# A change to a kernel

A Trainium2 kernel in raw Bass. Each change is traced through the code before it is run; then its result is given, and at the end why.

## The inputs

The reference program's inputs, by name, type and shape:

~~~text
x: float32 [16, 56, 128]
ctx_1024: float32 [16, 1500, 128]
mask_BxSxS2_ik1: int32 [16, 56, 1500]
g_xattn: float32 [2]
g_ffn: float32 [2]
L0_xattn_Wq: float32 [128, 128]
L0_xattn_bq: float32 [128]
L0_xattn_Wk: float32 [128, 128]
L0_xattn_bk: float32 [128]
L0_xattn_Wv: float32 [128, 128]
L0_xattn_bv: float32 [128]
L0_xattn_Wo: float32 [128, 128]
L0_xattn_bo: float32 [128]
L0_ffn_gate_w: float32 [128, 8]
L0_ffn_w1: float32 [8, 128, 512]
L0_ffn_b1: float32 [8, 512]
L0_ffn_w2: float32 [8, 512, 128]
L0_ffn_b2: float32 [8, 128]
L1_xattn_wq_kernel: float32 [128, 128]
L1_xattn_wq_bias: float32 [128]
L1_xattn_wk_kernel: float32 [128, 128]
L1_xattn_wk_bias: float32 [128]
L1_xattn_wv_kernel: float32 [128, 128]
L1_xattn_wv_bias: float32 [128]
L1_xattn_wo_kernel: float32 [128, 128]
L1_xattn_wo_bias: float32 [128]
L1_ffn_gate_W: float32 [128, 8]
L1_ffn_W1: float32 [8, 128, 64]
L1_ffn_b1: float32 [8, 64]
L1_ffn_W2: float32 [8, 64, 128]
L1_ffn_b2: float32 [8, 128]
L1_ffn_Ws1: float32 [128, 64]
L1_ffn_bs1: float32 [64]
L1_ffn_Ws2: float32 [64, 128]
L1_ffn_bs2: float32 [128]
L1_ffn_route_scale: float32 []
~~~

## The kernel

This version passes the check below. Parts that the changes do not touch are left out, as marked.

~~~python
from contextlib import ExitStack
import concourse.bass as bass
from concourse import mybir
ALU = mybir.AluOpType
ACT = mybir.ActivationFunctionType
AX = mybir.AxisListType
F32 = mybir.dt.float32
F16 = mybir.dt.float16
I32 = mybir.dt.int32
LAYERS = 2
B, S, D, S2 = 16, 56, 128, 1500
H = 16
HD = D // H
PAIRS = H // 2
PR = 2 * HD
G = B // 2
T = 2 * S
NB = LAYERS * B
KT, KP = 12, 125
CH, CW = 3, 500
KPC = CW // KP
MASK0 = 3 * PR
SHIFT0 = MASK0 + S
ROWS = SHIFT0 + 2
RING = 4
NMAX = CH * PAIRS
MAXES_PER_KT = NMAX // KT
E_LAG = 3
AV_LAG = E_LAG + 2
QK_SCALE = 4.0
EXP_SCALE = 1.0 / (QK_SCALE * QK_SCALE * float(HD) ** 0.5)
BIG = 32768.0
EPS = 1e-5
E0, F0C = 8, 4
E1, F1 = 8, 64
NE = 8
COLS = {}
# ... lines 38 to 41 left out
    COLS[_name] = (_at, _at + _n)
    _at += _n
NCOLS = _at
BO, GX, GF, RS, NBC = 0, 2 * D, 2 * D + 2, 2 * D + 4, 2 * D + 5
def has_k(s):
    return -1 <= s <= NB - 2
def has_v(s):
    return 0 <= s <= NB - 1
def has_m(s):
    return 0 <= s <= NB - 1
def has_q(s):
    return s % 2 == 1 and -1 <= s <= NB - 3
def has_a(s):
    return s % 2 == 1 and 3 <= s <= NB + 1
def has_f(s):
    return s % 2 == 0 and 4 <= s <= NB + 2
def has_end(s):
    return s % 2 == 1 and 5 <= s <= NB + 3
def is_batch(n):
    return 0 <= n < NB
def layer_of(n):
    return n // B
def tile_at(kt, lag):
    return (1, kt - lag) if kt >= lag else (2, kt - lag + KT)
def kv_uses(s):
    uses = []
    if has_k(s):
        uses += [(2, "k0", 1), (4, "k1", 1), (6, "k2", 1)]
    if has_v(s):
        uses += [(8, "v0", 1), (9, "v1", 1), (10, "v2", 1)]
    return uses
def fh_uses(s):
    uses = []
    if has_q(s):
        uses += [(6, "qT", 2), (7, "q", 1)]
    if has_a(s):
        uses += [(10, "h0", 1), (11, "h1", 1)]
    if has_f(s) and layer_of(s - 3) == 0:
        uses += [(e - 2, f"h{e}", 1) for e in range(2, 8)]
    return uses
def fy_uses(s):
    uses = []
    if has_m(s - 1):
# ... lines 85 to 87 left out
    if is_batch(s - 2):
        uses.append((5, "sum", 1))
    if has_a(s):
        uses += [(7, "y", 1), (9, "xT", 1), (10, "lg", 1)]
    if has_f(s):
        uses += [(2, "gT", 1)] + [(8 + i, f"y{i}", 1) for i in range(4)]
    return sorted(uses, key=lambda u: u[0])
def issued_before(uses, s, kt):
    if kt > 0:
        return [(0, u[1]) for u in uses(s) if u[0] == kt - 1]
    return [(1, u[1]) for u in uses(s - 1) if u[0] == KT - 1]
def experts_of(i):
    e = 4 * (i // 2) + i % 2
    return e, e + 2
def before(uses, s, freed=False):
    return sum(u[2] if freed else 1 for t in range(-1, s) for u in uses(t))
def upto(uses, s, name, freed=False):
    n = before(uses, s, freed)
    for u in uses(s):
        n += u[2] if freed else 1
        if u[1] == name:
            return n
    raise KeyError((s, name))
def links(s):
    n = 0
    if has_m(s - 1):
        n += 2
    if has_q(s):
        n += 2
    if is_batch(s - 2):
# ... lines 118 to 124 left out
    return n
def b_total(n):
    return 48 * min(n + 1, B) + 64 * max(0, n + 1 - B)
class Step:
    def __init__(self, s0, turn=None, turns=1):
        self.s, self.turn, self.turns = s0, turn, turns
    def at(self, f):
        v = f(self.s)
        if self.turn is None:
            return v
        d = f(self.s + 2) - v
        assert all(f(self.s + 2 * i) == v + i * d for i in range(self.turns))
        return v + self.turn * d if d else v
PEELED_AND_LOOPS = [-1, 0, 1, 2, 3, 4, (5, 5), 15, 16, 17, 18, 19, 20, (21, 4), 29, 30, 31, 32, 33, 34, 35]
def run_steps(eng, step):
    for item in PEELED_AND_LOOPS:
        if isinstance(item, tuple):
            s0, turns = item
            with eng.Fori(0, turns) as turn:
                step(Step(s0, turn, turns))
                step(Step(s0 + 1, turn, turns))
        else:
            step(Step(item))
def build(nc, x, ctxT, mask, wpack, bqrow, bcast, wo, bvc, w1_0, w2_0, b2_0, w1_1, w2_1, b2_1, ws2, bs1, out):
    with ExitStack() as ctx:
        def sb(name, shape, dt=F32):
            return ctx.enter_context(nc.sbuf_tensor(name, shape, dt))
        def ps(name, shape):
            return ctx.enter_context(nc.psum_tensor(name, shape, F32))
        def sem(name):
            return ctx.enter_context(nc.semaphore(name))
        W = sb("W", [128, NCOLS])
        def w(name):
            a, b = COLS[name]
            return W[:, a:b]
# ... lines 160 to 172 left out
        ident = sb("ident", [128, 128])
        ident16 = sb("ident16", [128, 128], F16)
        sel = sb("sel", [128, 128])
        rowmask = sb("rowmask", [128, 4])
        headmask = sb("headmask", [128, 2, 2, S])
        bvm = sb("bvm", [128, LAYERS, 2, 2, S])
        ones = sb("ones", [128, T])
        before_me = sb("before_me", [T, NE, NE])
        mhalf = sb("mhalf", [T, 1])
        pick = sb("pick", [S, H, S], F16)
        X = sb("X", [T, G * D])
        C = sb("C", [128, 2, S2])
        khi = sb("khi", [128, S2], F16)
        klo = sb("klo", [128, S2], F16)
        kop = sb("kop", [128, 2, PAIRS, S2], F16)
        qmax = sb("qmax", [128, 2, PAIRS, 2, S], F16)
        qexp = sb("qexp", [128, 2, PAIRS, 2, S], F16)
        V = sb("V", [128, 2, KT, PAIRS, 32])
        P = sb("P", [128, RING, PAIRS * T])
        maskin = sb("maskin", [T, S2], I32)
        maskop = sb("maskop", [T, S2], F16)
        shift_rows = maskin[0:1, :].bitcast(F16).rearrange("a (i n) -> a i n", i=2)
        masksink = sb("masksink", [T, S2], F16)
        masksum = sb("masksum", [T, 1])
        keep = sb("keep", [T, 1])
        stq, mvq = sb("stq", [T, 6]), sb("mvq", [T, 2])
        stf, mvf = sb("stf", [T, 6]), sb("mvf", [T, 2])
        veq, rsq, rkq = sb("veq", [T, 1]), sb("rsq", [T, 1]), sb("rkq", [T, 1])
        vef, rsf = sb("vef", [T, 1]), sb("rsf", [T, 1])
        xnq = sb("xnq", [T, D])
        xnqT = sb("xnqT", [128, T])
        keepT = sb("keepT", [1, T])
        qhi = sb("qhi", [128, T], F16)
        qlo = sb("qlo", [128, T], F16)
        mx = sb("mx", [T, 2, CH, PAIRS])
        m8 = sb("m8", [T, PAIRS])
        cc = sb("cc", [T, 2, PAIRS], F16)
        ct = sb("ct", [2 * PAIRS, T], F16)
        OM = sb("OM", [128, 2, 2 * T])
        rden = sb("rden", [128, 2 * T])
        ON0 = sb("ON0", [128, 2 * T])
        ON = sb("ON", [128, 2, 2, 2, S])
# ... lines 215 to 227 left out
        HR = sb("HR", [128, E0 * F0C, T])
# ... lines 229 to 236 left out
        c_in = [sem("c_in0"), sem("c_in1")]
        mask_in = sem("mask_in")
        init_p = sem("init_p")
        init_v = sem("init_v")
# ... lines 241 to 243 left out
        init_dma = sem("init_dma")
        kop_in = [sem(f"kop_in{c}") for c in range(CH)]
        qmax_in = sem("qmax_in")
        qexp_in = [sem("qexp_in0"), sem("qexp_in1")]
        shift_in = sem("shift_in")
        mask_done, masksum_done, keep_done = sem("mask_done"), sem("masksum_done"), sem("keep_done")
        khi_done = sem("khi_done")
        kv_ready, kv_free = sem("kv_ready"), sem("kv_free")
# ... lines 252 to 254 left out
        av_done, o_free = sem("av_done"), sem("o_free")
        fh_ready, fh_free = sem("fh_ready"), sem("fh_free")
        fy_ready, fy_free = sem("fy_ready"), sem("fy_free")
        statq_done, rstdq_done, xnq_done = sem("statq_done"), sem("rstdq_done"), sem("xnq_done")
        statf_done, rstdf_done, xnf_done = sem("statf_done"), sem("rstdf_done"), sem("xnf_done")
        on_done = sem("on_done")
        logit_done, gexp_done, gate_done = sem("logit_done"), sem("gexp_done"), sem("gate_done")
        gelu_done = sem("gelu_done")
        x_done = sem("x_done")
        dve_link, pool_link = sem("dve_link"), sem("pool_link")
        stored = sem("stored")
        passed = sem("passed")
        block = ctx.enter_context(nc.Block())
        def apart(eng):
            eng.sem_inc(passed, 1)
        def groups(f):
            return lambda s: sum(f(t) for t in range(-1, s))
        q_count, a_count, f_count = groups(has_q), groups(has_a), groups(has_f)
        def mask_count(s):
            return sum(has_q(t) and t + 1 >= B for t in range(-1, s))
        @block.sync
        def _(sp):
            sp.dma_start(W[:, :], wpack).then_inc(w_in, 16)
            sp.dma_start(C[:, 0, :], ctxT[0]).then_inc(c_in[0], 16)
            sp.dma_start(X[:, :].rearrange("t (g d) -> t g d", g=G),
                         x.rearrange("(g t) d -> t g d", g=G)).then_inc(x_in, 16)
            sp.dma_start(bq_row[:, :], bqrow).then_inc(w_in, 16)
            sp.dma_start(bc[:, :], bcast.partition_broadcast(128)).then_inc(w_in, 16)
            sp.wait_ge(init_v, 1)
            sp.wait_ge(init_p, 5)
            for b in range(2):
                sp.dma_start(kop[MASK0:SHIFT0, b, :, :],
                             maskop[0:S, :].unsqueeze(1).broadcast_to([S, PAIRS, S2])).then_inc(init_dma, 16)
                for i in range(2):
                    sp.dma_start(kop[SHIFT0 + i:SHIFT0 + i + 1, b, :, :],
                                 shift_rows[:, i:i + 1, :].broadcast_to([1, PAIRS, S2])).then_inc(init_dma, 16)
                sp.dma_start(qmax[MASK0:SHIFT0, b, :, :, :],
                             pick[:, :, :].rearrange("s (p j) q -> s p j q", j=2)).then_inc(init_dma, 16)
            def late_loads():
# ... lines 294 to 301 left out
                sp.dma_start(w2a[:, :, :, :], w2_0.rearrange("e (c f) d -> f e c d", c=F0C)).then_inc(f_in, 16)
                sp.dma_start(w1b[:, :, :], w1_1.rearrange("e d f -> d e f")).then_inc(f_in, 16)
                sp.dma_start(w2b[:, :, :], w2_1.rearrange("(c e) f d -> (e f) c d", e=2)).then_inc(f_in, 16)
                sp.dma_start(b2x[0:NE, 0, :], b2_0).then_inc(f_in, 16)
                sp.dma_start(b2x[:, 1, :], b2_1).then_inc(f_in, 16)
                sp.dma_start(ws2b[:, :], ws2).then_inc(f_in, 16)
                sp.dma_start(bs1b[:, :], bs1).then_inc(f_in, 16)
                sp.wait_ge(init_dma, 128)
                sp.dma_start(maskin[:, :], mask[0]).then_inc(mask_in, 16)
            def key_chunk(st, ahead, c):
                n, cols = st.s + ahead, slice(c * CW, (c + 1) * CW)
                dst = n % 2
                sp.wait_ge(kv_free, st.at(lambda s: upto(kv_uses, s + ahead - 1, f"k{c}", True)))
                apart(sp)
                if n >= 2:
                    sp.wait_ge(st_ready, st.at(lambda s: 2 * (KT * (s + ahead - 2) + KPC * (c + 1))))
                    apart(sp)
                if n >= B and c == 0 and n % 2 == 0:
                    sp.wait_ge(mask_done, st.at(lambda s: mask_count(s) + 1))
                    apart(sp)
                for row, part in ((0, khi), (PR, klo), (2 * PR, khi)):
                    sp.dma_start(kop[row:row + PR, dst, :, cols], part[:, cols]).then_inc(kop_in[c], 16)
                if n >= B:
                    half = S * (n % 2)
                    sp.dma_start(kop[MASK0:SHIFT0, dst, :, cols],
                                 maskop[half:half + S, cols].unsqueeze(1).broadcast_to([S, PAIRS, CW])
                                 ).then_inc(kop_in[c], 16)
            def step(st):
                s = st.s
                if has_m(s - 1):
                    sp.wait_ge(fy_free, st.at(lambda s: upto(fy_uses, s, "ct", True)))
                    apart(sp)
                    sp.dma_start(qexp[SHIFT0:ROWS, (s - 1) % 2, :, :, :].rearrange("r p j q -> r (p j q)"),
                                 ct[:, :]).then_inc(shift_in, 16)
                if has_k(s - 1):
                    key_chunk(st, 0, 2)
                if has_m(s):
                    if s == 0:
                        sp.wait_ge(init_dma, 128)
                    sp.wait_ge(qmax_in, st.at(lambda s: 96 * (s + 1)))
                    apart(sp)
                    if is_batch(s - 2):
                        sp.wait_ge(st_ready, st.at(lambda s: 2 * KT * (s - 1)))
                        apart(sp)
                    sp.dma_start(qexp[0:SHIFT0, s % 2, :, :, :], qmax[0:SHIFT0, s % 2, :, :, :]).then_inc(qexp_in[s % 2], 16)
                if s == 0:
                    late_loads()
                if has_k(s):
                    key_chunk(st, 1, 0)
                    if has_q(s):
                        sp.wait_ge(fh_free, st.at(lambda s: upto(fh_uses, s, "q", True)))
                        apart(sp)
                    if s >= 1:
                        sp.wait_ge(mx_ready, st.at(lambda s: NMAX * s))
                        apart(sp)
                        sp.wait_ge(qexp_in[(s - 1) % 2], st.at(lambda s: 16 * ((s - 1) // 2 + 1)))
                        apart(sp)
                    half = S * ((s + 1) % 2)
                    for row, part in ((0, qhi), (PR, qhi), (2 * PR, qlo)):
                        for j in range(2):
                            sp.dma_start(qmax[row + HD * j:row + HD * (j + 1), (s + 1) % 2, :, j, :],
                                         part[64 * j:64 * (j + 1), half:half + S]).then_inc(qmax_in, 16)
                if s % 2 == 0 and B <= s <= NB - 4:
                    group = st.at(lambda s: (s + 2 - B) // 2)
                    sp.wait_ge(mask_done, st.at(mask_count))
                    apart(sp)
                    src = mask[group] if isinstance(group, int) else mask[bass.ds(group, 1)].rearrange("a t k -> (a t) k")
                    sp.dma_start(maskin[:, :], src).then_inc(mask_in, 16)
                if has_k(s):
                    key_chunk(st, 1, 1)
                if 0 <= s <= NB - 3:
                    sp.wait_ge(kv_ready, st.at(lambda s: upto(kv_uses, s, "v2")))
                    apart(sp)
                    if st.turn is None:
                        src = ctxT[(s + 2) % B]
                    else:
                        src = ctxT[bass.ds(st.at(lambda s: s + 2 - (B if st.s >= B else 0)) & (B - 1), 1)].rearrange("a d k -> (a d) k")
                    sp.dma_start(C[:, s % 2, :], src).then_inc(c_in[s % 2], 16)
            run_steps(sp, step)
            sp.wait_ge(x_done, 2 * G)
            sp.dma_start(out.rearrange("(g t) d -> t g d", g=G),
                         X[:, :].rearrange("t (g d) -> t g d", g=G)).then_inc(stored, 16)
            sp.wait_ge(stored, 16)
        @block.gpsimd
        def _(pool):
            nc.gpsimd.memset(shift_rows[:, 0, :], -BIG).then_inc(init_p, 1)
            nc.gpsimd.memset(shift_rows[:, 1, :], -1.0).then_inc(init_p, 1)
            nc.gpsimd.memset(maskop[:, :], 0.0).then_inc(init_p, 1)
            nc.gpsimd.memset(pick[:, :, :], 0.0).then_inc(init_p, 1)
            pool.wait_ge(init_p, 4)
            nc.gpsimd.affine_select(out=pick[:, :, :], in_=pick[:, :, :], compare_op=ALU.not_equal, fill=BIG,
                                    base=0, pattern=[[0, H], [-1, S]], channel_multiplier=1).then_inc(init_p, 1)
            nc.gpsimd.memset(ident[:, :], 0.0).then_inc(init_p, 1)
            nc.gpsimd.memset(ident16[:, :], 0.0).then_inc(init_p, 1)
            nc.gpsimd.memset(sel[:, :], 0.0).then_inc(init_p, 1)
            nc.gpsimd.memset(before_me[:, :, :], 1.0).then_inc(init_p, 1)
            nc.gpsimd.memset(mhalf[:, :], -0.5).then_inc(init_p, 1)
            nc.gpsimd.memset(keep[:, :], 1.0).then_inc(init_p, 1)
            pool.wait_ge(init_p, 11)
            for m in (ident, ident16):
                nc.gpsimd.affine_select(out=m[:, :], in_=m[:, :], compare_op=ALU.not_equal, fill=1.0,
                                        base=0, pattern=[[-1, 128]], channel_multiplier=1).then_inc(init_p, 1)
            nc.gpsimd.affine_select(out=sel[:, :].rearrange("p (g i) -> p g i", g=4),
                                    in_=sel[:, :].rearrange("p (g i) -> p g i", g=4),
                                    compare_op=ALU.not_equal, fill=1.0, base=-PR,
                                    pattern=[[-32, 4], [0, 32]], channel_multiplier=1).then_inc(init_p, 1)
            nc.gpsimd.affine_select(out=before_me[:, :, :], in_=before_me[:, :, :], compare_op=ALU.is_gt, fill=0.0,
                                    base=0, pattern=[[1, NE], [-1, NE]], channel_multiplier=0).then_inc(init_p, 1)
            linked = [0]
            def link(ins):
                linked[0] += 1
                ins.then_inc(pool_link, 1)
            def pool_links(s):
                return sum(2 * has_q(t) + has_a(t) for t in range(-1, s))
            def step(st):
                s = st.s
                if has_q(s) and s + 1 >= B:
                    pool.wait_ge(mask_in, st.at(lambda s: 16 * (mask_count(s) + 1)))
                    apart(pool)
                    for c in range(CH):
                        pool.wait_ge(kop_in[c], st.at(b_total))
                        apart(pool)
                    if s + 1 > B:
                        pool.wait_ge(masksum_done, st.at(mask_count))
                        apart(pool)
                    nc.gpsimd.tensor_scalar(maskop[:, :], maskin[:, :], 0, -BIG, ALU.is_equal, ALU.mult
                                            ).then_inc(mask_done, 1)
                if has_q(s):
                    pool.wait_ge(statq_done, st.at(lambda s: q_count(s) + 1))
                    apart(pool)
                    nc.gpsimd.tensor_scalar(veq[:, :], mvq[:, 1:2], EPS, None, ALU.add).then_inc(pool_link, 1)
                    pool.wait_ge(pool_link, st.at(lambda s: pool_links(s) + 1))
                    nc.gpsimd.tensor_tensor(rsq[:, :], veq[:, :], mhalf[:, :], ALU.pow).then_inc(pool_link, 1)
                    pool.wait_ge(pool_link, st.at(lambda s: pool_links(s) + 2))
                    if s + 1 >= B:
                        pool.wait_ge(keep_done, st.at(lambda s: mask_count(s) + 1))
                    nc.gpsimd.tensor_tensor(rkq[:, :], rsq[:, :], keep[:, :], ALU.mult).then_inc(rstdq_done, 1)
                if has_a(s):
                    n = 2 * has_q(s) + 1
                    pool.wait_ge(statf_done, st.at(lambda s: a_count(s) + 1))
                    apart(pool)
                    nc.gpsimd.tensor_scalar(vef[:, :], mvf[:, 1:2], EPS, None, ALU.add).then_inc(pool_link, 1)
                    pool.wait_ge(pool_link, st.at(lambda s: pool_links(s) + n))
                    nc.gpsimd.tensor_tensor(rsf[:, :], vef[:, :], mhalf[:, :], ALU.pow).then_inc(rstdf_done, 1)
            run_steps(pool, step)
        @block.scalar
        def _(act):
            act.wait_ge(w_in, 48)
            nc.scalar.activation(gains[:, :], bc[:, GX:GX + 4], ACT.Tanh).then_inc(init_a, 1)
            act.wait_ge(init_v, 7)
            def exps(st, kt):
                back, tile = tile_at(kt, E_LAG)
                if not is_batch(st.s - back):
                    return
                slot = tile % RING
                for h in range(2):
                    act.wait_ge(st_ready, st.at(lambda s: 2 * (KT * (s - back) + tile) + h + 1))
                    if h == 0 and (st.s > back or tile >= RING):
                        act.wait_ge(av_done, st.at(lambda s: KT * (s - back) + tile - RING + 1))
                    nc.scalar.activation(P[0:KP, slot, h * 4 * T:(h + 1) * 4 * T], pST[0:KP, h, 0:4 * T], ACT.Exp,
                                         scale=EXP_SCALE).then_inc(exp_done, 1)
            def step(st):
                s = st.s
                for kt in range(KT):
                    exps(st, kt)
                    for use in [u[1] for u in kv_uses(s) if u[0] == kt]:
                        c = int(use[1])
                        act.wait_ge(kv_ready, st.at(lambda s: upto(kv_uses, s, use)))
                        if use[0] == "k":
                            if s >= 0:
                                act.wait_ge(kop_in[c], st.at(b_total))
                            nc.scalar.activation(khi[:, c * CW:(c + 1) * CW], pKV[:, 0:CW], ACT.Identity,
                                                 bias=w(f"bk{layer_of(s + 1)}"), scale=1.0).then_inc(khi_done, 1)
                        else:
                            if s >= 2:
                                act.wait_ge(av_done, st.at(lambda s: KT * (s - 1)))
                            nc.scalar.activation(
                                V[0:KP, s % 2, 4 * c:4 * c + 4, :, 0:PR].rearrange("k t p i -> k (t p) i"),
                                pKV[0:KP, :].rearrange("k (m i) -> k m i", i=PR), ACT.Copy).then_inc(kv_free, 1)
                    if kt == 4 and has_q(s) and s + 1 >= B:
                        act.wait_ge(mask_done, st.at(lambda s: mask_count(s) + 1))
                        nc.scalar.activation(masksink[:, :], maskop[:, :], ACT.Copy, accum_out=masksum[:, :]
                                             ).then_inc(masksum_done, 1)
                    if kt == 11 and has_a(s):
                        act.wait_ge(logit_done, st.at(lambda s: a_count(s) + 1))
                        if layer_of(s - 2) == 0:
                            nc.scalar.activation(ge[:, :], lg[:, :], ACT.Exp, bias=lneg[:, :], scale=1.0,
                                                 accum_out=gse[:, :]).then_inc(gexp_done, 1)
                        else:
                            nc.scalar.activation(ge[:, :], lg[:, :], ACT.Exp, scale=-1.0).then_inc(gexp_done, 1)
                    if kt == 7 and has_f(s):
                        act.wait_ge(fh_free, st.at(lambda s: before(fh_uses, s + 1, True)))
                        if layer_of(s - 3) == 0:
                            nc.scalar.activation(HR[:, :, :], HR[:, :, :], ACT.Gelu).then_inc(gelu_done, 2)
                        else:
                            nc.scalar.activation(HR[:, 0:4, :], HR[:, 0:4, :], ACT.Gelu).then_inc(gelu_done, 1)
                            nc.scalar.activation(HR[0:F1, 4, :], HR[0:F1, 4, :], ACT.Gelu).then_inc(gelu_done, 1)
            run_steps(act, step)
        @block.vector
        def _(dve):
            nc.vector.memset(qmax[:, :, :, :, :].rearrange("p b r j q -> p (b r j q)"), 0.0).then_inc(init_v, 1)
            dve.wait_ge(w_in, 48)
            for l in range(LAYERS):
                a = COLS[f"wq{l}"][0]
                nc.vector.tensor_scalar(W[:, a:a + 2 * D], W[:, a:a + 2 * D], QK_SCALE, None, ALU.mult).then_inc(init_v, 1)
            a = COLS["bk0"][0]
            nc.vector.tensor_scalar(W[:, a:a + 2], W[:, a:a + 2], QK_SCALE, None, ALU.mult).then_inc(init_v, 1)
            nc.vector.tensor_scalar(bq_row[:, :], bq_row[:, :], QK_SCALE, None, ALU.mult).then_inc(init_v, 1)
            Vf = V[:, :, :, :, :].rearrange("k b t p i -> k (b t p) i")
            nc.vector.memset(Vf[:, :, PR:PR + 1], 1.0).then_inc(init_v, 1)
# ... lines 512 to 517 left out
            def late_constants():
# ... lines 519 to 526 left out
                for j in range(2):
                    for l in range(LAYERS):
                        for r in range(2):
                            nc.vector.tensor_scalar(bvm[:, l, r, j, :], ones[:, 0:S], rowmask[:, j:j + 1],
                                                    bvE[:, l, r:r + 1], ALU.mult, ALU.mult).then_inc(init_l, 1)
                    nc.vector.tensor_scalar(headmask[:, :, j, :], ones[:, :].rearrange("p (r q) -> p r q", r=2),
                                            rowmask[:, j:j + 1], rowmask[:, 2:3], ALU.mult, ALU.add).then_inc(init_l, 1)
                for l in range(LAYERS):
                    nc.vector.tensor_scalar(tbo[:, l, :], bc[0:T, BO + l * D:BO + (l + 1) * D], gains[0:T, l:l + 1], None,
                                            ALU.mult).then_inc(init_l, 1)
                dve.wait_ge(init_l, 17)
                dve.wait_ge(f_in, 16 * 8)
            def links_before(s):
                return sum(links(t) for t in range(-1, s))
            def step(st):
                s = st.s
                linked = [0]
                def link(ins, alone=False):
                    linked[0] += 1
                    k = linked[0]
                    ins.then_inc(dve_link, 1)
                    dve.wait_ge(dve_link, st.at(lambda s: links_before(s) + k))
                    if alone:
                        apart(dve)
                def xg(f):
                    v = st.at(lambda s: D * (f(s) % G))
                    return X[:, bass.ds(v, D)] if st.turn is not None else X[:, v:v + D]
                def ready(sem_, uses, back, name):
                    dve.wait_ge(sem_, st.at(lambda s: upto(uses, s - back, name)))
                def freed(sem_, uses, back, name):
                    dve.wait_ge(sem_, st.at(lambda s: upto(uses, s - back, name, True)))
                def low_parts(back, use):
                    c, n = int(use[1]), s - back + 1
                    dve.wait_ge(khi_done, st.at(lambda s: CH * (s - back + 1) + c + 1))
                    nc.vector.scalar_tensor_tensor(
                        out=klo[:, c * CW:(c + 1) * CW], in0=pKV[:, 0:CW], scalar=w(f"bk{layer_of(n)}"),
                        in1=khi[:, c * CW:(c + 1) * CW], op0=ALU.add, op1=ALU.subtract).then_inc(kv_free, 1)
                def hidden(back, use):
# ... lines 565 to 575 left out
                    else:
                        nc.vector.tensor_scalar(HR[0:F1, 4, :], pFH[0:F1, 0:T], bs1b[:, 0:1], None, ALU.add
                                                ).then_inc(fh_free, 1)
                def from_fh(back, use):
                    if use == "qT":
                        ready(fh_ready, fh_uses, back, use)
                        nc.vector.tensor_copy(xnqT[:, :], pFH[:, 0:T]).then_inc(fh_free, 1)
                        nc.vector.tensor_copy(keepT[:, :], pFH[0:1, 128:128 + T]).then_inc(fh_free, 1)
                    elif use == "q":
                        ready(fh_ready, fh_uses, back, use)
                        if s > 0:
                            dve.wait_ge(qmax_in, st.at(lambda s: 96 * (s + 1)))
                        link(nc.vector.tensor_copy(qhi[:, :], pFH[:, 0:T]))
                        nc.vector.tensor_tensor(qlo[:, :], pFH[:, 0:T], qhi[:, :], ALU.subtract).then_inc(fh_free, 1)
                    else:
                        hidden(back, use)
                def from_fy(back, use):
                    ready(fy_ready, fy_uses, back, use)
                    l = layer_of(s - back - 2)
                    if use == "ct":
                        if s > 1:
                            dve.wait_ge(shift_in, st.at(lambda s: 16 * (s - 1)))
                        nc.vector.tensor_copy(ct[:, :], pFY[0:2 * PAIRS, 0:T // 2].bitcast(F16)).then_inc(fy_free, 1)
                    elif use == "sum":
                        nc.vector.reciprocal(rden[:, :], pFY[:, 0:2 * T]).then_inc(fy_free, 1)
                        freed(fy_free, fy_uses, back, use)
                        link(nc.vector.tensor_tensor(ON0[:, :], OM[:, s % 2, :], rden[:, :], ALU.mult))
                        nc.vector.tensor_tensor(ON[:, :, :, s % 2, :].rearrange("p r j q -> p (r j) q"),
                                                ON0[:, :].rearrange("p (n q) -> p n q", q=S),
                                                bvm[:, l, :, :, :].rearrange("p r j q -> p (r j) q"),
                                                ALU.add).then_inc(on_done, 1)
                    elif use == "y":
                        nc.vector.scalar_tensor_tensor(out=XF0[:, :], in0=pFY[0:T, 0:D], scalar=gains[0:T, l:l + 1],
                                                       in1=xg(lambda s: (s - 3) // 2), op0=ALU.mult, op1=ALU.add
                                                       ).then_inc(fy_free, 1)
                        freed(fy_free, fy_uses, back, use)
                        link(nc.vector.tensor_tensor(XF[:, :], XF0[:, :], tbo[:, l, :], ALU.add))
                        link(nc.vector.bn_stats(stf[:, :], XF[:, :]), alone=True)
                        nc.vector.bn_aggr(mvf[:, :], stf[:, :]).then_inc(statf_done, 1)
                    elif use == "xT":
                        nc.vector.tensor_copy(xnfT[:, :], pFY[:, 0:T]).then_inc(fy_free, 1)
                    elif use == "lg":
                        nc.vector.tensor_copy(lg[:, :], pFY[0:T, 0:NE]).then_inc(fy_free, 1)
                        freed(fy_free, fy_uses, back, use)
                        if l == 0:
                            link(nc.vector.tensor_reduce(lmax[:, :], lg[:, :], AX.X, ALU.max))
                        nc.vector.tensor_scalar(lneg[:, :], lmax[:, :] if l == 0 else lg[:, 0:1], -1.0, None,
                                                ALU.mult).then_inc(logit_done, 1)
                    elif use == "gT":
                        nc.vector.tensor_copy(gateT[:, :], pFY[0:NE + 1, 0:T]).then_inc(fy_free, 1)
                    elif use == "yb":
                        l = layer_of(s - 4)
                        nc.vector.tensor_tensor(acc[:, 0, :], pFY[0:T, 0:D], acc[:, 1, :], ALU.add).then_inc(fy_free, 1)
                        freed(fy_free, fy_uses, back, use)
                        nc.vector.scalar_tensor_tensor(out=xg(lambda s: (s - 5) // 2), in0=acc[:, 0, :],
                                                       scalar=gains[0:T, 2 + l:3 + l], in1=XF[:, :],
                                                       op0=ALU.mult, op1=ALU.add).then_inc(x_done, 1)
                    else:
                        for j, e in enumerate(experts_of(int(use[1]))):
                            y = pFY[0:T, j * D:(j + 1) * D]
                            if e == 0:
                                ins = nc.vector.tensor_scalar(acc[:, 0, :], y, gate[:, 0:1], None, ALU.mult)
                            else:
                                ins = nc.vector.scalar_tensor_tensor(out=acc[:, j, :], in0=y, scalar=gate[:, e:e + 1],
                                                                     in1=acc[:, 1 - j, :], op0=ALU.mult, op1=ALU.add)
                            if j:
                                ins.then_inc(fy_free, 1)
                                freed(fy_free, fy_uses, back, use)
                            else:
                                link(ins)
                def shares():
                    dve.wait_ge(gexp_done, st.at(lambda s: a_count(s)))
                    if layer_of(s - 3) == 0:
                        link(nc.vector.reciprocal(g1[:, 0:1], gse[:, :]))
                        link(nc.vector.tensor_scalar(gp[:, :], ge[:, :], g1[:, 0:1], None, ALU.mult))
                    else:
                        link(nc.vector.tensor_scalar(g1[:, :], ge[:, :], 1.0, None, ALU.add))
                        link(nc.vector.reciprocal(g2[:, :], g1[:, :]))
                        link(nc.vector.tensor_scalar(gp[:, :], g2[:, :], bc[0:T, RS:RS + 1], None, ALU.mult))
                    pj = gp[:, :].unsqueeze(1).broadcast_to([T, NE, NE])
                    pe_ = gp[:, :].unsqueeze(2).broadcast_to([T, NE, NE])
                    nc.vector.tensor_tensor(ggt[:, :, :], pj, pe_, ALU.is_gt)
                    link(nc.vector.tensor_tensor(geq[:, :, :], pj, pe_, ALU.is_equal))
                    link(nc.vector.tensor_tensor(gel[:, :, :], geq[:, :, :], before_me[:, :, :], ALU.mult))
                    link(nc.vector.tensor_tensor(grk[:, :, :], gel[:, :, :], ggt[:, :, :], ALU.add))
                    link(nc.vector.tensor_reduce(rank[:, :], grk[:, :, :], AX.X, ALU.add))
                    link(nc.vector.scalar_tensor_tensor(out=gsp[:, :], in0=rank[:, :], scalar=1.5, in1=gp[:, :],
                                                        op0=ALU.is_lt, op1=ALU.mult))
                    link(nc.vector.tensor_reduce(gden[:, :], gsp[:, :], AX.X, ALU.add))
                    link(nc.vector.reciprocal(grd[:, :], gden[:, :]))
                    nc.vector.tensor_scalar(gate[:, 0:NE], gsp[:, :], grd[:, :], None, ALU.mult).then_inc(gate_done, 1)
                if s == 1:
                    late_constants()
                for kt in range(KT):
                    if kt == 0 and has_m(s - 1):
                        dve.wait_ge(max_done, st.at(lambda s: NMAX * s))
                        link(nc.vector.tensor_reduce(m8[:, :], mx[:, (s - 1) % 2, :, :].rearrange("t c p -> t p c"), AX.X, ALU.max))
                        if s > 1:
                            dve.wait_ge(fy_ready, st.at(lambda s: upto(fy_uses, s - 1, "ct")))
                        link(nc.vector.tensor_scalar(cc[:, 0, :], m8[:, :], 1.0 / BIG, None, ALU.mult))
                        nc.vector.scalar_tensor_tensor(out=cc[:, 1, :], in0=cc[:, 0, :], scalar=-BIG, in1=m8[:, :],
                                                       op0=ALU.mult, op1=ALU.add).then_inc(cc_ready, 1)
                    if kt == AV_LAG and is_batch(s - 2):
                        dve.wait_ge(av_done, st.at(lambda s: KT * (s - 1)))
                        nc.vector.tensor_tensor(OM[:, s % 2, :], pO[:, 0:2 * T],
                                                headmask[:, :, :, :].rearrange("p r j q -> p (r j q)"),
                                                ALU.mult).then_inc(o_free, 1)
                    if has_m(s):
                        m = MAXES_PER_KT * kt
                        dve.wait_ge(mx_ready, st.at(lambda s: NMAX * s + m + 1))
                        nc.vector.tensor_reduce(mx[:, s % 2, m // PAIRS, m % PAIRS:m % PAIRS + 1],
                                                pMX[0:T, 0, 0:CW], AX.X, ALU.max).then_inc(max_done, 1)
                    if has_a(s) and kt == 9:
                        dve.wait_ge(rstdf_done, st.at(lambda s: a_count(s) + 1))
                        nc.vector.tensor_scalar(xnf[:, :], XF[:, :], mvf[:, 0:1], rsf[:, :],
                                                ALU.subtract, ALU.mult).then_inc(xnf_done, 1)
                    for back, use in issued_before(kv_uses, s, kt):
                        if use[0] == "k":
                            low_parts(back, use)
                    for back, use in issued_before(fy_uses, s, kt):
                        from_fy(back, use)
                    for back, use in issued_before(fh_uses, s, kt):
                        from_fh(back, use)
                    if has_m(s):
                        m = MAXES_PER_KT * kt + 1
                        dve.wait_ge(mx_ready, st.at(lambda s: NMAX * s + m + 1))
                        nc.vector.tensor_reduce(mx[:, s % 2, m // PAIRS, m % PAIRS:m % PAIRS + 1],
                                                pMX[0:T, 1, 0:CW], AX.X, ALU.max).then_inc(max_done, 1)
                    if has_f(s) and kt == 0:
                        shares()
                    if has_q(s) and kt == 1:
                        if s + 1 >= B:
                            dve.wait_ge(x_done, st.at(lambda s: (s + 1 - B) // 2 + 1))
                        link(nc.vector.bn_stats(stq[:, :], xg(lambda s: (s + 1) // 2)), alone=True)
                        nc.vector.bn_aggr(mvq[:, :], stq[:, :]).then_inc(statq_done, 1)
                    if has_q(s) and s + 1 >= B and kt == 5:
                        dve.wait_ge(masksum_done, st.at(lambda s: mask_count(s) + 1))
                        nc.vector.tensor_scalar(keep[:, :], masksum[:, :], -BIG * (S2 - 0.5), None, ALU.is_gt
                                                ).then_inc(keep_done, 1)
                    if has_q(s) and kt == 6:
                        dve.wait_ge(rstdq_done, st.at(lambda s: q_count(s) + 1))
                        nc.vector.tensor_scalar(xnq[:, :], xg(lambda s: (s + 1) // 2), mvq[:, 0:1], rkq[:, :],
                                                ALU.subtract, ALU.mult).then_inc(xnq_done, 1)
                assert linked[0] == links(s), (s, linked[0], links(s))
            run_steps(dve, step)
        @block.tensor
        def _(pe):
            pe.wait_ge(init_v, 5)
            pe.wait_ge(init_p, 15)
            def score_half(st, kt, h):
# ... lines 726 to 728 left out
                b = (st.s - back) % 2
                if tile == 0 and h == 0:
                    pe.wait_ge(qexp_in[b], st.at(lambda s: 16 * ((s - back) // 2 + 1)))
                    pe.wait_ge(shift_in, st.at(lambda s: 16 * (s - back + 1)))
                if st.s > back or tile > 0:
                    pe.wait_ge(exp_done, st.at(lambda s: 2 * (KT * (s - back) + tile) + h - 1))
                for i in range(4):
# ... lines 736 to 741 left out
            def weigh(st, kt):
# ... lines 743 to 750 left out
                for r in range(2):
                    pe.wait_ge(exp_done, st.at(lambda s: 2 * (KT * (s - back) + tile) + r + 1))
                    for g in range(4):
                        p = 4 * r + g
                        mm = nc.tensor.matmul(pO[32 * g:32 * (g + 1), r * T:(r + 1) * T],
                                              V[0:KP, b, tile, p, :], P[0:KP, tile % RING, p * T:(p + 1) * T],
                                              start=(tile == 0 and r == 0), stop=(tile == KT - 1), skip_group_check=True)
                mm.then_inc(av_done, 1)
            def max_scores(st, m):
# ... lines 760 to 764 left out
                if p == 0:
                    pe.wait_ge(kop_in[c], st.at(b_total))
                if st.s > 0 or m > 1:
                    pe.wait_ge(max_done, st.at(lambda s: NMAX * s + m - 1))
                nc.tensor.matmul(pMX[0:T, m % 2, 0:CW],
# ... lines 770 to 777 left out
                def free(sem_, uses, name):
                    first = before(uses, s) == 0 and uses(s)[0][1] == name
                    if not first:
                        def n(s):
                            u = [x for x in uses(s) if x[1] == name][0]
                            return upto(uses, s, name, True) - u[2]
                        pe.wait_ge(sem_, st.at(n))
# ... lines 785 to 881 left out
def kernel(**inputs):
# ... lines 883 to 885 left out
    def arr(name):
        return np.asarray(inputs[name])
    def pairs_last(a):
        return a.reshape(a.shape[:-1] + (PAIRS, PR)).swapaxes(-1, -2).reshape(a.shape)
# ... lines 890 to 916 left out
    for name, a in arrays.items():
        a = np.ascontiguousarray(a)
        given[f"in_{name}"] = a
        args.append(nc.dram_tensor(f"in_{name}", a.shape, mybir.dt.from_np(a.dtype), kind="ExternalInput").ap())
    args.append(nc.dram_tensor("out_0", (B * S, D), F32, kind="ExternalOutput").ap())
# ... lines 922 to 925 left out
~~~

## The check

Each version is built for the chip and then run in the instruction-level simulator with its race detector on. The run must end, and the outputs must be finite and agree with the reference within bounds. A version can fail by a data race, a semaphore race, a deadlock, NaN or inf, wrong values, a read of memory that it has not written, or a refusal by the build. The simulator fills memory that was never written with NaN and refuses most reads of bytes that still belong to an earlier tile. The race detector takes semaphore waits and drains, with what follows from them, as order. Queue order serves between TensorE's matmuls and transposes, except in the row-tile case below; on another engine it does not order a compute instruction's write after an earlier compute instruction's read, whatever the distance. It also counts as data races, when nothing orders them, two engines on one PSUM bank and 32-partition quadrant, reads included; two matmuls from different row tiles of one tiling mode into one bank and quadrant; and two Pool instructions in which different Q7 cores both read or both write the same 16 partitions, the cores being counted from each operand's start partition. A wait on an engine's compute instruction covers its earlier compute instructions. Most reads of SBUF or PSUM bytes last written under another tensor's name are refused, padding included.

## Change 1, to the kernel above

~~~diff
--- before.py
+++ after.py
@@ -57,6 +57,8 @@
     return s % 2 == 0 and 4 <= s <= NB + 2
 def has_end(s):
     return s % 2 == 1 and 5 <= s <= NB + 3
+def has_mask(s):
+    return s == 4 or s % 2 == 0 and B <= s <= NB - 4
 def is_batch(n):
     return 0 <= n < NB
 def layer_of(n):
@@ -192,7 +194,7 @@
         maskin = sb("maskin", [T, S2], I32)
         maskop = sb("maskop", [T, S2], F16)
         shift_rows = maskin[0:1, :].bitcast(F16).rearrange("a (i n) -> a i n", i=2)
-        masksink = sb("masksink", [T, S2], F16)
+        maskraw = sb("maskraw", [T, S2], F16)
         masksum = sb("masksum", [T, 1])
         keep = sb("keep", [T, 1])
         stq, mvq = sb("stq", [T, 6]), sb("mvq", [T, 2])
@@ -270,8 +272,8 @@
         def groups(f):
             return lambda s: sum(f(t) for t in range(-1, s))
         q_count, a_count, f_count = groups(has_q), groups(has_a), groups(has_f)
-        def mask_count(s):
-            return sum(has_q(t) and t + 1 >= B for t in range(-1, s))
+        mask_count = groups(lambda t: has_q(t) and t + 1 >= B)
+        maskraw_count = groups(has_mask)
         @block.sync
         def _(sp):
             sp.dma_start(W[:, :], wpack).then_inc(w_in, 16)
@@ -317,7 +319,7 @@
                     sp.wait_ge(st_ready, st.at(lambda s: 2 * (KT * (s + ahead - 2) + KPC * (c + 1))))
                     apart(sp)
                 if n >= B and c == 0 and n % 2 == 0:
-                    sp.wait_ge(mask_done, st.at(lambda s: mask_count(s) + 1))
+                    sp.wait_ge(masksum_done, st.at(lambda s: (s + ahead - B) // 2 + 1))
                     apart(sp)
                 for row, part in ((0, khi), (PR, klo), (2 * PR, khi)):
                     sp.dma_start(kop[row:row + PR, dst, :, cols], part[:, cols]).then_inc(kop_in[c], 16)
@@ -361,9 +363,9 @@
                         for j in range(2):
                             sp.dma_start(qmax[row + HD * j:row + HD * (j + 1), (s + 1) % 2, :, j, :],
                                          part[64 * j:64 * (j + 1), half:half + S]).then_inc(qmax_in, 16)
-                if s % 2 == 0 and B <= s <= NB - 4:
-                    group = st.at(lambda s: (s + 2 - B) // 2)
-                    sp.wait_ge(mask_done, st.at(mask_count))
+                if s >= B - 1 and has_mask(s + 1):
+                    group = st.at(lambda s: (s + 3 - B) // 2)
+                    sp.wait_ge(mask_done, st.at(maskraw_count))
                     apart(sp)
                     src = mask[group] if isinstance(group, int) else mask[bass.ds(group, 1)].rearrange("a t k -> (a t) k")
                     sp.dma_start(maskin[:, :], src).then_inc(mask_in, 16)
@@ -415,16 +417,13 @@
                 return sum(2 * has_q(t) + has_a(t) for t in range(-1, s))
             def step(st):
                 s = st.s
-                if has_q(s) and s + 1 >= B:
-                    pool.wait_ge(mask_in, st.at(lambda s: 16 * (mask_count(s) + 1)))
+                if has_mask(s):
+                    pool.wait_ge(mask_in, st.at(lambda s: 16 * (maskraw_count(s) + 1)))
                     apart(pool)
-                    for c in range(CH):
-                        pool.wait_ge(kop_in[c], st.at(b_total))
+                    if s >= B:
+                        pool.wait_ge(masksum_done, st.at(maskraw_count))
                         apart(pool)
-                    if s + 1 > B:
-                        pool.wait_ge(masksum_done, st.at(mask_count))
-                        apart(pool)
-                    nc.gpsimd.tensor_scalar(maskop[:, :], maskin[:, :], 0, -BIG, ALU.is_equal, ALU.mult
+                    nc.gpsimd.tensor_scalar(maskraw[:, :], maskin[:, :], 0, -BIG, ALU.is_equal, ALU.mult
                                             ).then_inc(mask_done, 1)
                 if has_q(s):
                     pool.wait_ge(statq_done, st.at(lambda s: q_count(s) + 1))
@@ -480,7 +479,9 @@
                                 pKV[0:KP, :].rearrange("k (m i) -> k m i", i=PR), ACT.Copy).then_inc(kv_free, 1)
                     if kt == 4 and has_q(s) and s + 1 >= B:
                         act.wait_ge(mask_done, st.at(lambda s: mask_count(s) + 1))
-                        nc.scalar.activation(masksink[:, :], maskop[:, :], ACT.Copy, accum_out=masksum[:, :]
+                        for c in range(CH):
+                            act.wait_ge(kop_in[c], st.at(b_total))
+                        nc.scalar.activation(maskop[:, :], maskraw[:, :], ACT.Copy, accum_out=masksum[:, :]
                                              ).then_inc(masksum_done, 1)
                     if kt == 11 and has_a(s):
                         act.wait_ge(logit_done, st.at(lambda s: a_count(s) + 1))
@@ -675,6 +676,10 @@
                         link(nc.vector.tensor_scalar(cc[:, 0, :], m8[:, :], 1.0 / BIG, None, ALU.mult))
                         nc.vector.scalar_tensor_tensor(out=cc[:, 1, :], in0=cc[:, 0, :], scalar=-BIG, in1=m8[:, :],
                                                        op0=ALU.mult, op1=ALU.add).then_inc(cc_ready, 1)
+                    for back, use in issued_before(fy_uses, s, kt):
+                        from_fy(back, use)
+                    for back, use in issued_before(fh_uses, s, kt):
+                        from_fh(back, use)
                     if kt == AV_LAG and is_batch(s - 2):
                         dve.wait_ge(av_done, st.at(lambda s: KT * (s - 1)))
                         nc.vector.tensor_tensor(OM[:, s % 2, :], pO[:, 0:2 * T],
@@ -692,10 +697,6 @@
                     for back, use in issued_before(kv_uses, s, kt):
                         if use[0] == "k":
                             low_parts(back, use)
-                    for back, use in issued_before(fy_uses, s, kt):
-                        from_fy(back, use)
-                    for back, use in issued_before(fh_uses, s, kt):
-                        from_fh(back, use)
                     if has_m(s):
                         m = MAXES_PER_KT * kt + 1
                         dve.wait_ge(mx_ready, st.at(lambda s: NMAX * s + m + 1))
~~~

### Trace

1. Hunks in order.
 - `has_mask(s)` added.
 - `masksink` becomes `maskraw`, same shape and dtype.
 - `mask_count` is rewritten through `groups`, and `maskraw_count` is new.
 - sp `key_chunk`: the wait for even n, chunk 0 moves from `mask_done` to `masksum_done`.
 - sp mask load: moves from even steps to the odd step before, with a new group index and `mask_done` count.
 - Pool: the conversion moves to `has_mask` steps, writes `maskraw`, and loses three `kop_in` waits.
 - ScalarE: the copy reads `maskraw`, writes `maskop`, and gains three `kop_in` waits.
 - VectorE: the `from_fy` and `from_fh` loops move ahead of the OM product, the first maximum, xnf and `low_parts` (two hunks).

2. Trips. B=16, NB=32. `has_mask` holds at 4, 16, 18, ..., 28, which is 8 steps. `has_q(s) and s + 1 >= B` holds at 15, 17, ..., 29, also 8. sp reloads at s=15, 17, ..., 27 with `(s + 3 - B) // 2` = 1, 2, ..., 7; group 0 comes from `late_loads`. `mask_count` keeps its old values. In loop (21, 4), step 21 covers 21, 23, 25, 27 and step 22 covers 22, 24, 26, 28, so each predicate is uniform. `maskraw_count` is 4, 5, 6, 7 for s=21, 23, 25, 27, linear as `Step.at` asserts. In loop (5, 5) no `has_mask` step occurs.

3. Can `maskin` be overwritten before Pool reads it? At s=15 sp waits `mask_done` >= 1, Pool's step 4. At s=17 it waits 2, Pool's step 16; at s=27 it waits 7, Pool's step 26. Pool waits `mask_in` 16 at s=4, 32 at s=16, 128 at s=28. Each reload is issued after the conversion that waited on the previous load, so no two loads share `mask_in` in flight. `shift_rows` aliases `maskin`, and its readers are closed by the printed `sp.wait_ge(init_dma, 128)` before the first load.

4. `maskraw`: first written by Pool at s=4 under that name and read by ScalarE at s=15 after `mask_done` >= 1. At s=17 ScalarE waits 2, at s=29 it waits 8; Pool supplied these at 16 and 28. Is it overwritten too early? Pool at s=16 waits `masksum_done` >= `maskraw_count(16)` = 1, ScalarE's step 15; at s=18 it waits 2, step 17. Both directions are ordered, and the data belong to the right group.

5. `maskop`: who reads it when ScalarE writes? At s=15 no kop DMA has used it except the initial ones. Those finish through `init_dma` 128, the mask load, `mask_in`, Pool step 4 and `mask_done`; Pool's memset is on the same chain through `init_p`. At s=17 ScalarE waits `kop_in[c]` >= b_total(17) = 768 + 128 = 896 for each c, so keys 16 and 17 have landed. Could key 18 raise the count early? Its chunk 0 waits `masksum_done` >= (18 - 16)//2 + 1 = 2, the very copy at s=17, and chunks 1 and 2 follow on the sp queue. A full count therefore means full landing. Odd keys need no new wait, because sp has already seen the group's copy.

6. The new sp counts: n=16 waits 1, n=18 waits 2, n=22 waits 4, n=28 waits 7, n=30 waits 8. ScalarE produces 8 in all.

7. Waits removed from Pool: `kop_in` for all c, plus the old masksum wait. Did anything lean on them? `masksum` is rewritten at s=17 while VectorE read it at s=15 kt 5. ScalarE's `mask_done` >= 2 covers Pool's step 16, and Pool's step 15 already waited `keep_done` >= 1, which is that VectorE read. For `keep`, VectorE itself waited `rstdq_done` at the preceding odd step, which covers Pool's read of it. `rkq` is rewritten after `statq_done`, which lies after VectorE's read. These hold without `kop_in`.

8. Does the earlier wait on chunk 2 form a cycle? ScalarE at step s kt 4 waits for key s chunk 2, issued at the start of sp step s after `ct`, `kv_free` for k2 of s-1 and `st_ready`. Formerly ScalarE at the same place waited for `mask_done`, and Pool gave it only after the same three `kop_in` counts; that older wait list contains the new one. sp now waits for the copy only in `key_chunk(st, 1, 0)`, after issuing chunk 2 of key s and the qexp copy. Pool step 16 needs the load from sp step 15, which comes after copy 1, and copy 2 at s=17 comes later. The chain runs forward.

9. Operands. Pool reads int32 and writes fp16 in SBUF, as before. ScalarE Copy reads fp16 and writes fp16 with the fp32 `masksum`. Values are 0 or -32768, exact in fp16, so the sum and `keep` are unchanged. Four waits precede one activation; the Trainium skill does not say that this is limited, and PE has three in a row in `score_half`.

10. The VectorE move, for deadlock. The added loops are outside the `kt == 0` block, and fy still precedes fh. At kt, VectorE now waits for uses of PE kt-1 before maximum m=2kt. PE's `max_scores(m)` waits for max_done NMAX*s + m - 1, so with VectorE through kt-1 PE may issue m=2kt and 2kt+1. At kt=5, maxima 0 to 9 are done, so PE may issue 10 and 11. PE's exact order is left out, but a use of kt-1 needs no maximum of VectorE kt unless PE runs three maxima ahead, and nothing printed does that. `sum` (kt 5) is taken at VectorE kt 6, after OM at kt 5. `xT` (kt 9) needs xnf at kt 9, and no fy or fh use at kt 8 exists on odd steps. `low_parts` at 3, 5, 7 come after uses of PE 2, 4, 6, while the next kv uses are at 4, 6, 8. No backward edge appears.

11. The same move, for VectorE against itself, where queue order does not cover a write after a read. The moved code lost the `mx_ready` wait for m=2kt. Does any write need it?
 - `sum`: rden's previous reader was linked. ON0's previous reader (ON add) is covered by `freed` on the rden instruction, and so is the OM write.
 - `y`: the XF write comes after `freed`, which covers yb's and xnf's reads of XF.
 - Expert uses: each acc write is followed by `link` or `freed`.
 - `lg`: `freed` follows the copy, then the lmax link.
 - `q`: qhi is rewritten two steps after qlo read it, past many links.
 - `stq`: `rstdq_done` covers the earlier bn_aggr.
 
 None rests on the lost wait.

12. Cross-engine readers of moved writes: xnfT, gateT, xnqT and ON are read by PE, and each new write follows `fy_ready` or `fh_ready` of a later PE matmul, which covers PE's earlier ones. `ct` has `shift_in`; qhi and qlo have `qmax_in`. PSUM reads of pFY and pFH sit between ready and free as before. Links keep their per-step total, so `assert linked[0] == links(s)` is unaffected. fy_free and fh_free keep their order. The left-out part of `hidden` writes HR; the Gelu at kt 7 waits for all fh_free of the step, and VectorE reaches h7 (PE kt 5) at kt 6.

13. Weighing: no fault was found. The riskiest new access is ScalarE's write of `maskop` against the kop DMAs that read it, closed by `act.wait_ge(kop_in[c], st.at(b_total))` together with sp's `masksum_done` wait. The remaining doubt is the unseen PE order around the moved VectorE loops. The forecast is that the version passes.

Verdict before the run: it passes the check (chance of passing: 83 in 100).

### Result

The version passed the check.

## Why change 1 passed

A near version deadlocked:

~~~text
DeadlockException: Deadlock detected!
simulate(): machine quiescent with 40 timeline(s) still parked — deadlock:
  core 0 I-1147: parked on SemWait { wait: SyncWait { sync_type: semaphore, id: 122, ant_name: Some("keep_done"), wait_mode: sem_ge_imm, wait_value: Some(1), wait_reg: None }, receive_overhead_ns: 35 }
  core 0 I-1966: parked on SemWait { wait: SyncWait { sync_type: semaphore, id: 120, ant_name: Some("mask_done"), wait_mode: sem_ge_imm, wait_value: Some(1), wait_reg: None }, receive_overhead_ns: 4 }
[cut]
~~~

From that version to this one:

~~~diff
--- before.py
+++ after.py
@@ -59,5 +59,5 @@
     return s % 2 == 1 and 5 <= s <= NB + 3
 def has_mask(s):
-    return s % 2 == 0 and B - 2 <= s <= NB - 4
+    return s == 4 or s % 2 == 0 and B <= s <= NB - 4
 def is_batch(n):
     return 0 <= n < NB
@@ -364,5 +364,5 @@
                             sp.dma_start(qmax[row + HD * j:row + HD * (j + 1), (s + 1) % 2, :, j, :],
                                          part[64 * j:64 * (j + 1), half:half + S]).then_inc(qmax_in, 16)
-                if s % 2 and has_mask(s + 1) and s >= B:
+                if s >= B - 1 and has_mask(s + 1):
                     group = st.at(lambda s: (s + 3 - B) // 2)
                     sp.wait_ge(mask_done, st.at(maskraw_count))
~~~

Each predicate is evaluated in Python on `st.s`, so a loop emits only what its first trip's steps need. The item `(5, 5)` builds steps 5 and 6 and repeats them up to 13 and 14. The first mask conversion is therefore safe only in a peeled step. `return s == 4 or s % 2 == 0 and B <= s <= NB - 4` puts it at 4, which is peeled; the others fall at 16, 18, 20 and in `(21, 4)`, whose step 22 runs as 22, 24, 26, 28.

The near version put the first at `B - 2` = 14. `has_mask(6)` is false, so no conversion is emitted for 14. ScalarE at step 15 then waits `mask_done` >= 1, Pool at step 15 waits `keep_done` >= 1, and `keep_done` needs `masksum_done` from ScalarE. These are the two printed waits; the message names no engine, so the match is likely.

Its load condition with `s >= B` also skipped step 15, so group 1 was never loaded. Past the first hang, Pool at 16 would wait `mask_in` >= 32 while sp at 17 waited `mask_done` >= 2 before the next load (not run). `s >= B - 1` restores that load. The rule comes from the code: `step(Step(s0 + 1, turn, turns))` inside `eng.Fori`.

On a chip. No chip run of this version is shown, and a pass in the simulator leaves that open.

The trace in hindsight. The trace reached the right outcome. Step 2 decided it: the peel list was checked and it was recorded that "In loop (5, 5) no `has_mask` step occurs"; steps 3 and 4 then matched eight loads, eight conversions and eight copies. Step 13 ranked the `maskop` write as riskiest, while the near version broke on the peel.

One false detail, step 11: "`freed` follows the copy, then the lmax link". That link is issued only under `if l == 0`; for layer 1, `freed` alone orders the `lg` read.

Step 10 rested on PE's left-out order, and its "no fy or fh use at kt 8 exists on odd steps" on the partly omitted `fy_uses`. The pass shows, in the simulator only, that neither hid a deadlock; it does not print the omitted lines.

To carry over. When a change moves work to another step of a partly peeled, partly looped schedule whose Python conditions see only the first trip, check that each required step is peeled or that its condition holds on the loop's first trip. Then count loads, conversions and consumers against the semaphore targets.
